# Self-attention output projection moved from plain fp32 to the three-product float32r split, with its weight staging, head-turn drains and semaphores

A Trainium2 kernel in raw Bass, reviewed for correctness before it was run.

## The reference

~~~python
import numpy as np
import jax
import jax.numpy as jnp
def _softmax(x, axis=-1):
    return jax.nn.softmax(x, axis=axis)
def _gelu(x):
    return jax.nn.gelu(x, approximate=True)
def _silu(x):
    return jax.nn.silu(x)
def _sigmoid(x):
    return jax.nn.sigmoid(x)
def _layernorm(x, axis=-1, eps=1e-05):
    m = jnp.mean(x, axis=axis, keepdims=True)
    v = jnp.var(x, axis=axis, keepdims=True)
    return (x - m) / jnp.sqrt(v + eps)
def _scatter_add(tgt, idx, src, axis=0):
    return tgt.at[idx].add(src)
def _segment_sum(src, seg, n):
    return jax.ops.segment_sum(src, seg, n)
kernel_name = 'mk_decoder_preln_d1_seqx_r4_6592c0'
def setup_inputs(seed: int=0):
    np.random.seed(seed)
    _w = jnp.asarray
    def _rec_inputs():
        import jax
        import jax.numpy as jnp
        _rk = jax.random.key(seed)
        x = -0.0002928 + 1 * jax.random.normal(jax.random.fold_in(_rk, 1), (32, 100, 256), jnp.float32)
        _lenS = 100 - jax.random.randint(jax.random.fold_in(_rk, 7), (32,), 0, max(1, 100 // 4) + 1, jnp.int32)
        _lenS2 = 361 - jax.random.randint(jax.random.fold_in(_rk, 8), (32,), 0, max(1, 361 // 4) + 1, jnp.int32)
        _ctx_1024P = jax.random.normal(jax.random.fold_in(_rk, 11), (32, 16, 256), jnp.float32)
        _ctx_1024c = jax.random.dirichlet(jax.random.fold_in(_rk, 511), 0.3 * jnp.ones((16,), jnp.float32), (32, 361))
        _ctx_1024t = jnp.einsum('bsk,bkd->bsd', _ctx_1024c, _ctx_1024P)
        _ctx_1024t = _ctx_1024t * jax.lax.rsqrt(jnp.mean(jnp.square(_ctx_1024t)) + 1e-12) * 0.953939
        ctx_1024 = 4.13588e-05 + 0.999923 * (_ctx_1024t + 0.3 * jax.random.normal(jax.random.fold_in(_rk, 611), (32, 361, 256), jnp.float32))
        _validS = jnp.arange(100)[None, :] < _lenS[:, None]
        _validS2 = jnp.arange(361)[None, :] < _lenS2[:, None]
        _causal = jnp.tril(jnp.ones((100, 100), dtype=bool))
        mask_Bx1x1xS2_if1 = jnp.where(jnp.ones((32, 1, 1, 361), dtype=bool), 1, 0).astype(jnp.int32)
        return (x, ctx_1024, mask_Bx1x1xS2_if1)
    x, ctx_1024, mask_Bx1x1xS2_if1 = _rec_inputs()
    def _L0_attn_setup():
        import jax, jax.numpy as jnp
        import numpy as np
        N_HEADS = 16
        HIDDEN = 256
        HEAD_DIM = 64
        BSZ = 4
        SEQ = 256
        SCALE = HEAD_DIM ** (-0.5)
        key = jax.random.key(seed)
        k_x, k_q, k_k, k_v, k_o = jax.random.split(key, 5)
        s = HIDDEN ** (-0.5)
        return {'x': jax.random.normal(k_x, (BSZ, SEQ, HIDDEN), dtype=jnp.float32), 'wq': jax.random.normal(k_q, (N_HEADS * HEAD_DIM, HIDDEN), dtype=jnp.float32) * s, 'wk': jax.random.normal(k_k, (N_HEADS * HEAD_DIM, HIDDEN), dtype=jnp.float32) * s, 'wv': jax.random.normal(k_v, (N_HEADS * HEAD_DIM, HIDDEN), dtype=jnp.float32) * s, 'wo': jax.random.normal(k_o, (HIDDEN, N_HEADS * HEAD_DIM), dtype=jnp.float32) * s}
    _L0_attn_all = _L0_attn_setup()
    _L0_attn_in = {k: v for k, v in _L0_attn_all.items() if k in ('wq', 'wk', 'wv', 'wo')}
    del _L0_attn_all
    def _L0_xattn_setup():
        import jax, jax.numpy as jnp
        import numpy as np
        D_MODEL = 256
        NUM_HEADS = 16
        HEAD_DIM = D_MODEL // NUM_HEADS
        def _split_heads(x):
            B, L, _ = x.shape
            return x.reshape(B, L, NUM_HEADS, HEAD_DIM).transpose(0, 2, 1, 3)
        key = jax.random.key(seed)
        ks = jax.random.split(key, 12)
        B, Lq, Lkv = (4, 256, 512)
        s = 1.0 / np.sqrt(D_MODEL)
        inp = {'decoder_hidden': jax.random.normal(ks[0], (B, Lq, D_MODEL), jnp.float32), 'encoder_hidden': jax.random.normal(ks[1], (B, Lkv, D_MODEL), jnp.float32), 'encoder_mask': jnp.ones((B, 1, 1, Lkv), jnp.int32), 'Wq': jax.random.normal(ks[2], (D_MODEL, D_MODEL), jnp.float32) * s, 'bq': jnp.zeros((D_MODEL,), jnp.float32), 'Wk': jax.random.normal(ks[3], (D_MODEL, D_MODEL), jnp.float32) * s, 'bk': jnp.zeros((D_MODEL,), jnp.float32), 'Wv': jax.random.normal(ks[4], (D_MODEL, D_MODEL), jnp.float32) * s, 'bv': jnp.zeros((D_MODEL,), jnp.float32), 'Wo': jax.random.normal(ks[5], (D_MODEL, D_MODEL), jnp.float32) * s, 'bo': jnp.zeros((D_MODEL,), jnp.float32)}
        return inp
    _L0_xattn_all = _L0_xattn_setup()
    _L0_xattn_in = {k: v for k, v in _L0_xattn_all.items() if k in ('Wq', 'bq', 'Wk', 'bk', 'Wv', 'bv', 'Wo', 'bo')}
    del _L0_xattn_all
    def _L0_ffn_setup():
        import jax, jax.numpy as jnp
        import numpy as np
        E = 8
        EPS = 1e-05
        key = jax.random.key(seed)
        ks = jax.random.split(key, 6)
        d, f = (256, 1024)
        B, S = (2, 256)
        x = jax.random.normal(ks[0], (B, S, d), dtype=jnp.float32)
        c = jax.random.normal(ks[1], (d, E), dtype=jnp.float32)
        q, _ = jnp.linalg.qr(c)
        centroids = (0.1 * q.T).astype(jnp.float32)
        w1 = jax.random.normal(ks[2], (E, d, f), dtype=jnp.float32) / np.sqrt(d).astype(np.float32)
        b1 = jnp.zeros((E, f), dtype=jnp.float32)
        w2 = jax.random.normal(ks[3], (E, f, d), dtype=jnp.float32) * 0.02
        b2 = jnp.zeros((E, d), dtype=jnp.float32)
        gamma = jnp.ones((E, d), dtype=jnp.float32)
        beta = jnp.zeros((E, d), dtype=jnp.float32)
        return dict(x=x, centroids=centroids, w1=w1, b1=b1, w2=w2, b2=b2, gamma=gamma, beta=beta)
    _L0_ffn_all = _L0_ffn_setup()
    _L0_ffn_in = {k: v for k, v in _L0_ffn_all.items() if k in ('centroids', 'w1', 'b1', 'w2', 'b2', 'gamma', 'beta')}
    del _L0_ffn_all
    return {'x': x, 'ctx_1024': ctx_1024, 'mask_Bx1x1xS2_if1': mask_Bx1x1xS2_if1, 'L0_attn_wq': _L0_attn_in['wq'], 'L0_attn_wk': _L0_attn_in['wk'], 'L0_attn_wv': _L0_attn_in['wv'], 'L0_attn_wo': _L0_attn_in['wo'], 'L0_xattn_Wq': _L0_xattn_in['Wq'], 'L0_xattn_bq': _L0_xattn_in['bq'], 'L0_xattn_Wk': _L0_xattn_in['Wk'], 'L0_xattn_bk': _L0_xattn_in['bk'], 'L0_xattn_Wv': _L0_xattn_in['Wv'], 'L0_xattn_bv': _L0_xattn_in['bv'], 'L0_xattn_Wo': _L0_xattn_in['Wo'], 'L0_xattn_bo': _L0_xattn_in['bo'], 'L0_ffn_centroids': _L0_ffn_in['centroids'], 'L0_ffn_w1': _L0_ffn_in['w1'], 'L0_ffn_b1': _L0_ffn_in['b1'], 'L0_ffn_w2': _L0_ffn_in['w2'], 'L0_ffn_b2': _L0_ffn_in['b2'], 'L0_ffn_gamma': _L0_ffn_in['gamma'], 'L0_ffn_beta': _L0_ffn_in['beta']}
def reference(x, ctx_1024, mask_Bx1x1xS2_if1, L0_attn_wq, L0_attn_wk, L0_attn_wv, L0_attn_wo, L0_xattn_Wq, L0_xattn_bq, L0_xattn_Wk, L0_xattn_bk, L0_xattn_Wv, L0_xattn_bv, L0_xattn_Wo, L0_xattn_bo, L0_ffn_centroids, L0_ffn_w1, L0_ffn_b1, L0_ffn_w2, L0_ffn_b2, L0_ffn_gamma, L0_ffn_beta):
    import jax
    import jax.numpy as jnp
    def _L0_attn_ref(x, wq, wk, wv, wo):
        import jax, jax.numpy as jnp
        import numpy as np
        N_HEADS = 16
        HIDDEN = 256
        HEAD_DIM = 64
        BSZ = 4
        SEQ = 256
        SCALE = HEAD_DIM ** (-0.5)
        bsz, seqlen, _ = x.shape
        xq = jnp.einsum('bsh,oh->bso', x, wq)
        xk = jnp.einsum('bsh,oh->bso', x, wk)
        xv = jnp.einsum('bsh,oh->bso', x, wv)
        xq = xq.reshape(bsz, N_HEADS, seqlen, HEAD_DIM)
        xk = xk.reshape(bsz, N_HEADS, seqlen, HEAD_DIM)
        xv = xv.reshape(bsz, N_HEADS, seqlen, HEAD_DIM)
        scores = jnp.einsum('bhid,bhjd->bhij', xq, xk) * SCALE
        scores = jax.nn.softmax(scores, axis=-1)
        out = jnp.einsum('bhij,bhjd->bhid', scores, xv)
        out = out.reshape(bsz, seqlen, N_HEADS * HEAD_DIM)
        return jnp.einsum('bso,ho->bsh', out, wo)
    def _L0_xattn_ref(decoder_hidden, encoder_hidden, encoder_mask, Wq, bq, Wk, bk, Wv, bv, Wo, bo):
        import jax, jax.numpy as jnp
        import numpy as np
        D_MODEL = 256
        NUM_HEADS = 16
        HEAD_DIM = D_MODEL // NUM_HEADS
        def _split_heads(x):
            B, L, _ = x.shape
            return x.reshape(B, L, NUM_HEADS, HEAD_DIM).transpose(0, 2, 1, 3)
        B, Lq, _ = decoder_hidden.shape
        q = _split_heads(decoder_hidden @ Wq.T + bq)
        k = _split_heads(encoder_hidden @ Wk.T + bk)
        v = _split_heads(encoder_hidden @ Wv.T + bv)
        scale = 1.0 / np.sqrt(HEAD_DIM).astype(np.float32)
        scores = jnp.einsum('bhqd,bhkd->bhqk', q, k) * scale
        scores = jnp.where(encoder_mask == 0, jnp.float32(-jnp.inf), scores)
        attn = jax.nn.softmax(scores, axis=-1)
        out = jnp.einsum('bhqk,bhkd->bhqd', attn, v)
        out = out.transpose(0, 2, 1, 3).reshape(B, Lq, D_MODEL)
        return out @ Wo.T + bo
    def _L0_ffn_ref(x, centroids, w1, b1, w2, b2, gamma, beta):
        import jax, jax.numpy as jnp
        import numpy as np
        E = 8
        EPS = 1e-05
        B, S, d = x.shape
        feats = x.reshape(-1, d)
        aff = feats @ centroids.T
        eid = jnp.argmax(aff, axis=1)
        mu = jnp.mean(feats, axis=-1, keepdims=True)
        var = jnp.var(feats, axis=-1, keepdims=True)
        xhat = (feats - mu) * jax.lax.rsqrt(var + EPS)
        out = jnp.zeros_like(feats)
        for e in range(E):
            mask = (eid == e).astype(feats.dtype)[:, None]
            h = xhat * gamma[e] + beta[e]
            y = feats + jax.nn.relu(h @ w1[e] + b1[e]) @ w2[e] + b2[e]
            alpha = jax.nn.sigmoid(feats @ centroids[e])[:, None]
            out = out + mask * (alpha * y + (1.0 - alpha) * feats)
        return out.reshape(B, S, d)
    x = x + _L0_attn_ref(_layernorm(x, axis=-1), L0_attn_wq, L0_attn_wk, L0_attn_wv, L0_attn_wo)
    x = x + _L0_xattn_ref(_layernorm(x, axis=-1), ctx_1024, mask_Bx1x1xS2_if1, L0_xattn_Wq, L0_xattn_bq, L0_xattn_Wk, L0_xattn_bk, L0_xattn_Wv, L0_xattn_bv, L0_xattn_Wo, L0_xattn_bo)
    x = x + _L0_ffn_ref(_layernorm(x, axis=-1), L0_ffn_centroids, L0_ffn_w1, L0_ffn_b1, L0_ffn_w2, L0_ffn_b2, L0_ffn_gamma, L0_ffn_beta)
    return x
_drawn_inputs = setup_inputs
def setup_inputs(seed=0):
    import zlib
    import numpy as np
    out = dict(_drawn_inputs(seed))
    spreads = {'L0_xattn_bq': (0.0, 0.289),
     'L0_xattn_bk': (0.0, 0.8),
     'L0_xattn_bv': (0.0, 0.1),
     'L0_xattn_bo': (0.0, 0.1),
     'L0_ffn_b1': (0.0, 0.709),
     'L0_ffn_b2': (0.0, 0.328),
     'L0_ffn_gamma': (1.0, 0.6),
     'L0_ffn_beta': (0.0, 0.734)}
    factors = {}
    for name, (base, spread) in spreads.items():
        noise = np.random.default_rng([zlib.crc32(name.encode()), seed]).standard_normal(out[name].shape)
        drawn = base * np.exp(spread * noise) if base else spread * noise
        out[name] = jnp.asarray(drawn.astype(out[name].dtype))
    for name, factor in factors.items():
        out[name] = (out[name] * factor).astype(out[name].dtype)
    return out
~~~

## The kernel before

This version passed the check below.

Parts that the change does not touch are left out, as marked.

~~~python
from contextlib import ExitStack
import concourse.bass as bass
from concourse import mybir
F32 = mybir.dt.float32
F32R = mybir.dt.float32r
I32 = mybir.dt.int32
U32 = mybir.dt.uint32
ALU = mybir.AluOpType
ACT = mybir.ActivationFunctionType
AX_X = mybir.AxisListType.X
B, S, D = 32, 100, 256
KD = D // 128
EPS = 1e-5
H1, HD1 = 16, 64
O1 = H1 * HD1
QUAD = 4
QUADS = B // QUAD
QT_TOK = QUAD * S
GH = 4
GB = H1 // GH
GQ = QUAD * GB
ROWS = S * O1 // HD1
NT = O1 // 128
# ... lines 24 to 26 left out
KT = [121, 121, 119]
KT0 = [0, 121, 242]
HG = 8
NEG = -1.0e30
E, F = 8, 1024
NF = F // 128
T = 256
TILES = (B * S + E * (T - 1)) // T
SLOTS = TILES * T
ROWW = D + 1
NO_TOKEN = 100000.0
def split3(pe, out, hi_l, lo_l, hi_r, lo_r, first, last):
    pe.matmul(out, hi_l, lo_r, start=first, stop=False)
    pe.matmul(out, lo_l, hi_r, start=False, stop=False)
    return pe.matmul(out, hi_l, hi_r, start=False, stop=last)
def constants(nc, c):
    with nc.semaphore("pool_step") as pool_step, nc.Block() as block:
        @block.gpsimd
        def _(pool):
# ... lines 46 to 54 left out
            pool.affine_select(out=c.ident[:], in_=c.ident[:], compare_op=ALU.not_equal, fill=1.0, base=0,
                               pattern=[[-1, 128]], channel_multiplier=1).then_inc(pool_step, 1)
            pool.affine_select(out=c.neg_ident[:], in_=c.neg_ident[:], compare_op=ALU.not_equal, fill=-1.0, base=0,
                               pattern=[[-1, 128]], channel_multiplier=1).then_inc(pool_step, 1)
            pool.affine_select(out=c.before[:], in_=c.before[:], compare_op=ALU.is_gt, fill=0.0, base=0,
                               pattern=[[1, S]], channel_multiplier=-1).then_inc(pool_step, 1)
            pool.affine_select(out=c.head_of[:], in_=c.head_of[:], compare_op=ALU.is_ge, fill=0.0, base=0,
                               pattern=[[-HD2, HG]], channel_multiplier=1).then_inc(pool_step, 1)
            pool.wait_ge(pool_step, 12)
            pool.affine_select(out=c.head_of[:], in_=c.head_of[:], compare_op=ALU.is_ge, fill=0.0, base=HD2 - 1,
                               pattern=[[HD2, HG]], channel_multiplier=-1).then_inc(pool_step, 1)
        @block.vector
# ... lines 67 to 76 left out
    if isinstance(b, int):
        return tensor[:, b, cols]
    return tensor[:, bass.ds(b, 1), cols].rearrange("p b d -> p (b d)")
def self_attention(nc, c, x, wqkT, wvT, woT, v_dram, xs):
    with ExitStack() as ctx:
        def sb(name, shape, dt=F32):
            return ctx.enter_context(nc.sbuf_tensor(name, shape, dt))
        def psum(name, shape, dt=F32):
            return ctx.enter_context(nc.psum_tensor(name, shape, dt))
        def sem(name):
            return ctx.enter_context(nc.semaphore(name))
        w_stage = sb("w_stage", [128, 2, KD, O1])
        w_hi = sb("w_hi", [128, 3, KD, O1], F32R)
        w_lo = sb("w_lo", [128, 3, KD, O1], F32R)
        wo_sb = sb("wo_sb", [128, NT, D])
        stats = sb("stats", [S, QUAD, 6])
        mv = sb("mv", [S, QUAD, 2])
        var_eps = sb("var_eps", [S, QUAD])
        rstd = sb("rstd", [S, QUAD])
        xn = sb("xn", [S, QUAD, D])
        x_hi = sb("x_hi", [128, KD, QT_TOK], F32R)
        x_lo = sb("x_lo", [128, KD, QT_TOK], F32R)
        q_t = sb("q_t", [128, 2, ROWS])
        k_t = sb("k_t", [128, 2, ROWS])
        v_tok = sb("v_tok", [S, QUAD, O1])
        v_ext = sb("v_ext", [S, QUAD, H1, HD1 + 1])
        row_max = sb("row_max", [S, 2, GH])
        diag = sb("diag", [S, 2, GH, S], F32R)
        probs = sb("probs", [S, 2, GH * S])
        recip = sb("recip", [S, 2, GH])
        o_norm = sb("o_norm", [S, 2, GH * HD1])
        o_t = sb("o_t", [128, 2, ROWS // 2])
        ps_p = [psum(f"ps_p{i}", [128, 512]) for i in range(2)]
        ps_s = [psum(f"ps_s{i}", [128, 512]) for i in range(2)]
        ps_t = [psum(f"ps_t{i}", [128, 512]) for i in range(2)]
        ps_o = [psum("ps_o", [128, 512]), ps_p[1]]
        ps_ot = psum("ps_ot", [128, 512])
        ps_y = [ps_p[0], ps_ot]
        dve_passed = sem("dve_passed_a")
        pool_passed = sem("pool_passed_a")
        x_first = sem("x_first")
        x_loaded = sem("x_loaded")
        w_loaded = [sem(f"w_loaded{i}") for i in range(3)]
        w_hi_ready = sem("w_hi_ready")
        w_lo_ready = sem("w_lo_ready")
        wo_loaded = sem("wo_loaded")
        ones_ready = sem("ones_ready")
        stats_ready = sem("stats_ready")
        mv_ready = sem("mv_ready")
        eps_added = sem("eps_added")
        rstd_ready = sem("rstd_ready")
        xn_ready = sem("xn_ready")
        filled = sem("filled")
        drained_act = sem("drained_act")
        drained_dve = sem("drained_dve")
        v_stored = [sem(f"v_stored{i}") for i in range(QUAD)]
        v_loaded = [sem(f"v_loaded{i}") for i in range(QUAD)]
        scores_ready = sem("scores_ready")
# ... lines 135 to 140 left out
        o_ready = sem("o_ready")
        ot_ready = sem("ot_ready")
        ot_copied_act = sem("ot_copied_act")
        ot_copied_dve = sem("ot_copied_dve")
        y_ready = sem("y_ready")
        x1_ready = sem("x1_ready")
        FQ, FV = KD, KD + 2 * NT
        FILLS = FV + 2 * QUAD
# ... lines 149 to 152 left out
        ROUNDS = GQ // 2
        AHEAD = {ROUNDS + 1: FQ, ROUNDS + 2: FQ + 1}
        TAIL = 3
        def batch_of(g):
            return 2 * (g // (2 * GB)) + g % 2
        def quarter_of(g):
            return g % (2 * GB) // 2
        def in_round(r):
            return (2 * r, 2 * r + 1) if 0 <= r < ROUNDS else ()
        def last_round_of_pair(r):
            return 0 <= r < ROUNDS and r % GB == GB - 1
        def spread(copy, f, a):
            t, dst = (f - FQ) // 2, (q_t if (f - FQ) % 2 == 0 else k_t)
            src = bank(f)[64 * a:64 * a + 64, 0:QT_TOK].rearrange("p (i s) -> p i s", s=S)
            for odd in range(2):
                out = dst[64 * odd:64 * odd + 64, :, :].rearrange("p i (s c) -> p i s c", c=H1)[:, :, :, 2 * t + a]
                ins = copy(out, src[:, odd::2, :])
            return ins
        def copy_ot(copy, g, a):
            src = ps_ot[64 * a:64 * a + 64, 2 * S * (g % 2):2 * S * (g % 2 + 1)].rearrange("p (w k two) -> p w k two", w=2, two=2)
            for odd in range(2):
                base = quarter_of(g) * GH * S // 2
                out = o_t[64 * odd:64 * odd + 64, g % 2, base:base + GH * S // 2].rearrange(
                    "p (w a k) -> p w a k", w=2, a=2)[:, :, a, :]
                ins = copy(out, src[:, :, :, odd])
            return ins
        block = ctx.enter_context(nc.Block())
        @block.sync
        def _(sp):
            for q in range(QUADS):
                sp.dma_start(c.x[:, QUAD * q:QUAD * (q + 1), 0:D],
                             x[QUAD * q:QUAD * (q + 1)].rearrange("b s d -> s b d")
                             ).then_inc(x_loaded if q else x_first, 16)
            sp.dma_start(wo_sb[:], woT.rearrange("(t p) n -> p t n", p=128)).then_inc(wo_loaded, 16)
            sp.wait_ge(wo_loaded, 16)
            sp.dma_start(xs.rearrange("(k p) d -> p k d", p=128),
                         c.empty[:].unsqueeze(1).to_broadcast([128, SLOTS // 128, ROWW])).then_inc(c.xs_cleared, 16)
            with sp.Fori(0, QUADS) as q:
                for pair in (0, 2):
                    for i in (pair, pair + 1):
                        sp.wait_ge(drained_act, q * FILLS + (FV + 2 * i + 2))
                        sp.wait_ge(drained_dve, q * FILLS + (FV + 2 * i + 2))
                        sp.dma_start(v_dram[bass.ds(q * QUAD + i, 1)].rearrange("b s n -> s (b n)"),
                                     v_tok[:, i, :]).then_inc(v_stored[i], 16)
                    for i in (pair, pair + 1):
                        sp.wait_ge(v_stored[i], q * 16 + 16)
                        sp.dma_start(v_ext[:, i, :, 0:HD1],
                                     v_dram[bass.ds(q * QUAD + i, 1)].rearrange(
                                         "b s n -> (b s n)").rearrange(
                                         "(h j d) -> j h d", j=S, d=HD1)).then_inc(v_loaded[i], 16)
        @block.scalar
        def _(act):
            for i, w in enumerate((wqkT[:, 0:O1], wqkT[:, O1:2 * O1], wvT)):
                if i >= 2:
                    act.wait_ge(w_lo_ready, i - 1)
                act.dma_start(w_stage[:, i % 2], w.rearrange("(k p) n -> p k n", p=128)).then_inc(w_loaded[i], 16)
                if i == 0:
                    continue
                act.wait_ge(w_loaded[i - 1], 16)
                act.copy(w_hi[:, i - 1], w_stage[:, (i - 1) % 2]).then_inc(w_hi_ready, 1)
            act.wait_ge(w_loaded[2], 16)
            act.copy(w_hi[:, 2], w_stage[:, 0]).then_inc(w_hi_ready, 1)
            def leading_bits(q):
                for k in range(KD):
                    act.wait_ge(filled, q * FILLS + (k + 1))
                    act.copy(x_hi[:, k], bank(k)[:, 0:QT_TOK]).then_inc(drained_act, 1)
            def heads_out(q, f):
                act.wait_ge(filled, q * FILLS + (f + 1))
                spread(act.copy, f, 0).then_inc(drained_act, 1)
            def quad(q, last):
                for f in range(FQ + 2, FV):
                    heads_out(q, f)
                for r in range(-1, ROUNDS + TAIL):
                    for f in values_in(r):
                        i, v = (f - FV) // 2, (f - FV) % 2
                        act.wait_ge(filled, q * FILLS + (f + 1))
                        act.copy(v_tok[0:64, i, 512 * v:512 * (v + 1)], bank(f)[0:64, :]).then_inc(drained_act, 1)
                    if r == ROUNDS and not last:
                        leading_bits(q + 1)
                    if r in AHEAD and not last:
                        heads_out(q + 1, AHEAD[r])
                    for g in in_round(r - 1):
                        act.wait_ge(shifted_ready, q * GQ + (g + 1))
                        if g >= 2:
                            act.wait_ge(pv_ready, q * GQ + (g - 1))
                        act.activation(probs[:, g % 2], ps_t[g % 2][0:S, 0:GH * S], ACT.Exp,
                                       scale=HD1 ** -0.5).then_inc(probs_ready, 1)
                    for g in in_round(r - 2):
                        act.wait_ge(ot_ready, q * GQ + (g - g % 2 + 2))
                        if g == 2 * GB:
                            act.wait_ge(y_ready, q * QUAD + 2)
                        copy_ot(act.copy, g, 0).then_inc(ot_copied_act, 1)
            leading_bits(0)
            for f in AHEAD.values():
                heads_out(0, f)
            with act.Fori(0, QUADS - 1) as q:
                quad(q, False)
            quad(QUADS - 1, True)
        @block.gpsimd
        def _(pool):
            pool.memset(v_ext[:, :, :, HD1:HD1 + 1], 1.0).then_inc(ones_ready, 1)
            def inverse_root(q):
                pool.wait_ge(mv_ready, q * QUAD + QUAD)
                pool.sem_inc(pool_passed, 1)
# ... lines 257 to 260 left out
            def quad(q, last):
                for g in range(GQ):
                    pool.wait_ge(max_ready, q * GQ + (g + 1))
                    if g >= 2:
                        pool.wait_ge(shifted_ready, q * GQ + (g - 1))
                    pool.tensor_tensor(diag[:, g % 2],
                                       c.neg_ident[0:S, 0:S].unsqueeze(1).to_broadcast([S, GH, S]),
                                       row_max[:, g % 2].unsqueeze(2).to_broadcast([S, GH, S]),
                                       ALU.mult).then_inc(diag_ready, 1)
                    if g == 7 and not last:
                        inverse_root(q + 1)
            with pool.Fori(0, QUADS - 1) as q:
                quad(q, False)
            quad(QUADS - 1, True)
        @block.vector
        def _(dve):
            def moments(q):
# ... lines 278 to 281 left out
                for i in range(QUAD):
                    dve.bn_aggr(mv[:, i], stats[:, i]).then_inc(mv_ready, 1)
            def low_bits(i):
                dve.wait_ge(w_hi_ready, i + 1)
                dve.tensor_tensor(w_lo[:, i], w_stage[:, i % 2], w_hi[:, i].bitcast(F32),
                                  ALU.subtract).then_inc(w_lo_ready, 1)
            dve.wait_ge(x_first, 16)
            moments(0)
            low_bits(0)
            def normalize(q):
                dve.wait_ge(rstd_ready, q + 1)
                for i in range(QUAD):
                    dve.tensor_scalar(xn[:, i], at_batch(c.x, q * QUAD + i, slice(0, D)), mv[:, i, 0:1],
                                      rstd[:, i:i + 1], ALU.subtract, ALU.mult).then_inc(xn_ready, 1)
            normalize(0)
            low_bits(1)
            low_bits(2)
            dve.wait_ge(x_loaded, 16 * (QUADS - 1))
            def trailing_bits(q):
                for k in range(KD):
                    dve.wait_ge(drained_act, q * FILLS + (k + 1))
                    dve.tensor_tensor(x_lo[:, k], bank(k)[:, 0:QT_TOK], x_hi[:, k].bitcast(F32),
                                      ALU.subtract).then_inc(drained_dve, 1)
            def heads_out(q, f):
                dve.wait_ge(filled, q * FILLS + (f + 1))
                spread(dve.tensor_copy, f, 1).then_inc(drained_dve, 1)
            def quad(q, last):
                for f in range(FQ + 2, FV):
                    heads_out(q, f)
                for r in range(-1, ROUNDS + TAIL):
                    for g in in_round(r):
                        dve.wait_ge(scores_ready, q * GQ + (g + 1))
                        if g >= 2:
                            dve.wait_ge(diag_ready, q * GQ + (g - 1))
                        dve.reduce_max(row_max[:, g % 2], ps_s[g % 2][0:S, 0:GH * S].rearrange(
                            "p (h j) -> p h j", h=GH), AX_X).then_inc(max_ready, 1)
                    for f in values_in(r):
                        i, v = (f - FV) // 2, (f - FV) % 2
# ... lines 320 to 322 left out
                    for g in in_round(r - 2):
                        dve.wait_ge(pv_ready, q * GQ + (g + 1))
                        o = ps_o[g % 2][0:S, 0:GH * (HD1 + 1)].rearrange("p (h d) -> p h d", h=GH)
                        dve.reciprocal(recip[:, g % 2], o[:, :, HD1]).then_inc(recip_ready, 1)
                        dve.wait_ge(recip_ready, q * GQ + (g + 1))
                        if g >= 2:
                            dve.wait_ge(ot_ready, q * GQ + (g - 1))
                        dve.tensor_tensor(o_norm[:, g % 2].rearrange("p (h d) -> p h d", h=GH), o[:, :, 0:HD1],
                                          recip[:, g % 2].unsqueeze(2).to_broadcast([S, GH, HD1]),
                                          ALU.mult).then_inc(o_ready, 1)
                    if r == ROUNDS and not last:
                        trailing_bits(q + 1)
                    if r in AHEAD and not last:
                        heads_out(q + 1, AHEAD[r])
                    for g in in_round(r - 3):
                        if last_round_of_pair(r - 3):
                            i = batch_of(g)
                            dve.wait_ge(y_ready, q * QUAD + (i - i % 2 + 2))
                            xb = at_batch(c.x, q * QUAD + i, slice(0, D))
                            dve.tensor_tensor(xb, ps_y[i // 2][0:S, D * (i % 2):D * (i % 2 + 1)], xb,
                                              ALU.add).then_inc(x1_ready, 1)
                    for g in in_round(r - 2):
                        dve.wait_ge(ot_ready, q * GQ + (g - g % 2 + 2))
                        if g == 2 * GB:
                            dve.wait_ge(y_ready, q * QUAD + 2)
                        copy_ot(dve.tensor_copy, g, 1).then_inc(ot_copied_dve, 1)
                    if r == 3 and not last:
                        moments(q + 1)
                    if r == 5 and not last:
                        normalize(q + 1)
            trailing_bits(0)
            for f in AHEAD.values():
                heads_out(0, f)
            with dve.Fori(0, QUADS - 1) as q:
                quad(q, False)
            quad(QUADS - 1, True)
        @block.tensor
        def _(pe):
# ... lines 361 to 368 left out
            def heads_in(q, f):
# ... lines 370 to 375 left out
                for k in range(KD):
                    ins = split3(pe, bank(f)[:, 0:QT_TOK], w_hi[:, qk, k, 128 * t:128 * (t + 1)],
                                 w_lo[:, qk, k, 128 * t:128 * (t + 1)], x_hi[:, k], x_lo[:, k],
                                 k == 0, k == KD - 1)
                ins.then_inc(filled, 1)
            def quad(q, last):
                for f in range(FQ + 2, FV):
                    heads_in(q, f)
                def values(f):
                    i, v = (f - FV) // 2, (f - FV) % 2
                    pe.wait_ge(drained_act, q * FILLS + (f - 1))
                    pe.wait_ge(drained_dve, q * FILLS + (f - 1))
                    if f == FV and isinstance(q, int) and q == 0:
                        pe.wait_ge(w_lo_ready, 3)
                        pe.wait_ge(wo_loaded, 16)
                    for k in range(KD):
                        ins = split3(pe, bank(f)[0:S, :], x_hi[:, k, S * i:S * (i + 1)],
                                     x_lo[:, k, S * i:S * (i + 1)], w_hi[:, 2, k, 512 * v:512 * (v + 1)],
                                     w_lo[:, 2, k, 512 * v:512 * (v + 1)], k == 0, k == KD - 1)
                    ins.then_inc(filled, 1)
                def head(src, g, h):
                    i = batch_of(g)
                    lo, r = 64 * (i % 2), (quarter_of(g) * GH + h) * S
                    return src[lo:lo + 64, i // 2, r:r + S]
                for r in range(-1, ROUNDS + TAIL):
                    pair = in_round(r)
                    if r == 0:
                        pe.wait_ge(drained_act, q * FILLS + FV)
                        pe.wait_ge(drained_dve, q * FILLS + FV)
                    if pair and r >= 1:
                        pe.wait_ge(max_ready, q * GQ + 2 * r)
                    for h in range(GH):
                        for g in pair:
                            ins = pe.matmul(ps_s[g % 2][0:S, S * h:S * (h + 1)], head(q_t, g, h), head(k_t, g, h),
                                            start=True, stop=True)
                            if h == GH - 1:
                                ins.then_inc(scores_ready, 1)
                    for f in values_in(r):
# ... lines 414 to 417 left out
                    for g in in_round(r - 2):
                        i = batch_of(g)
                        if quarter_of(g) == 0:
                            pe.wait_ge(v_loaded[i], q * 16 + 16)
                        pe.wait_ge(probs_ready, q * GQ + (g + 1))
                        if g >= 2:
                            pe.wait_ge(o_ready, q * GQ + (g - 1))
                        for h in range(GH):
                            ins = pe.matmul(ps_o[g % 2][0:S, (HD1 + 1) * h:(HD1 + 1) * (h + 1)],
                                            probs[:, g % 2, S * h:S * (h + 1)],
                                            v_ext[:, i, quarter_of(g) * GH + h, :], start=True, stop=True)
                        ins.then_inc(pv_ready, 1)
                    if r == ROUNDS and not last:
                        pe.wait_ge(max_ready, q * GQ + GQ)
                        turn_x(q + 1)
                    if r in AHEAD and not last:
                        if AHEAD[r] % 2 == 0:
                            pe.wait_ge(x1_ready, q * QUAD + 2)
                        else:
                            pe.wait_ge(o_ready, q * GQ + GQ)
                        heads_in(q + 1, AHEAD[r])
                    pair = in_round(r - 1)
                    if pair and r >= 2:
                        pe.wait_ge(probs_ready, q * GQ + 2 * (r - 1))
                    for h in range(GH):
                        for g in pair:
                            pe.matmul(ps_t[g % 2][0:S, S * h:S * (h + 1)], head(k_t, g, h), head(q_t, g, h),
                                      start=(h == 0), stop=False, skip_group_check=True)
                    for g in pair:
                        pe.wait_ge(diag_ready, q * GQ + (g + 1))
                        pe.matmul(ps_t[g % 2][0:S, 0:GH * S], c.ones_r[0:S, 0:S],
                                  diag[:, g % 2].rearrange("p h j -> p (h j)"), start=False, stop=True,
                                  skip_group_check=True).then_inc(shifted_ready, 1)
                    for g in in_round(r - 3):
                        if last_round_of_pair(r - 3):
                            i = batch_of(g)
                            pe.wait_ge(ot_copied_act, q * GQ + (2 * (r - 3) + 2))
                            pe.wait_ge(ot_copied_dve, q * GQ + (2 * (r - 3) + 2))
                            if i >= 2:
                                pe.wait_ge(x1_ready, q * QUAD + 2)
                            heads = o_t[:, i % 2, :].rearrange("p (s t) -> p t s", t=NT)
                            for t in range(NT):
                                ins = pe.matmul(ps_y[i // 2][0:S, D * (i % 2):D * (i % 2 + 1)], heads[:, t, :],
                                                wo_sb[:, t, :], start=(t == 0), stop=(t == NT - 1))
                            ins.then_inc(y_ready, 1)
                    for g in in_round(r - 2):
                        pe.wait_ge(o_ready, q * GQ + (g + 1))
                        if g == 0:
                            reach(pe, x1_ready, q * QUAD)
                        if g >= 2:
                            pe.wait_ge(ot_copied_act, q * GQ + (g - g % 2))
                            pe.wait_ge(ot_copied_dve, q * GQ + (g - g % 2))
                        for w in range(2):
                            ins = pe.transpose(ps_ot[:, 2 * S * (g % 2) + S * w:2 * S * (g % 2) + S * (w + 1)],
                                               o_norm[:, g % 2, 128 * w:128 * (w + 1)], c.ident[0:S, 0:S])
                        ins.then_inc(ot_ready, 1)
            turn_x(0)
            pe.wait_ge(w_lo_ready, 2)
            for f in AHEAD.values():
                heads_in(0, f)
            quad(0, False)
            with pe.Fori(1, QUADS - 1) as q:
                quad(q, False)
            quad(QUADS - 1, True)
def paired(eng, emit):
    emit(0, 0, False)
# ... lines 484 to 491 left out
def cross_attention(nc, c, ctx_in, mask, maskT, wq, wk, wv, wo, bq, bk, bv, bo):
    with ExitStack() as ctx:
        def sb(name, shape, dt=F32):
            return ctx.enter_context(nc.sbuf_tensor(name, shape, dt))
        def psum(name, shape, dt=F32):
            return ctx.enter_context(nc.psum_tensor(name, shape, dt))
        def sem(name):
            return ctx.enter_context(nc.semaphore(name))
        KP = KT[0]
# ... lines 501 to 588 left out
        ACT_OF = {0: 1, 1: 2, XT: 3, Q0: 4, K0: 5, K0 + 1: 6}
        DVE_OF = {0: 1, 1: 2, K0: 3, K0 + 1: 4, V0: 5, V0 + 1: 6, V0 + 2: 7}
        NA, ND = len(ACT_OF), len(DVE_OF)
# ... lines 592 to 601 left out
        def _(sp):
            for dst, src in ((wk_st, wk), (wv_st, wv), (wq_sb, wq), (wo_sb, wo)):
                sp.dma_start(dst[:], src.rearrange("(k p) n -> p k n", p=128)).then_inc(w_loaded, 16)
            sp.dma_start(bq_sb[:], bq).then_inc(w_loaded, 16)
            sp.dma_start(bk_sb[:], bk).then_inc(w_loaded, 16)
            sp.dma_start(bv_sb[:], bv.rearrange("(o n) -> o n", o=1).to_broadcast([KP, D])).then_inc(w_loaded, 16)
            sp.dma_start(bo_sb[:], bo.rearrange("(o n) -> o n", o=1).to_broadcast([S, D])).then_inc(w_loaded, 16)
            sp.wait_ge(key_mask_cleared, 1)
            for kt in range(3):
# ... lines 611 to 626 left out
        def _(pool):
# ... lines 628 to 632 left out
            pool.wait_ge(mask_t_loaded, 48)
            pool.wait_ge(w_loaded, 16 * 8)
            pool.tensor_scalar(key_bias[:], mask_t[:], 0.0, NEG, ALU.is_equal, ALU.mult).then_inc(key_mask_ready, 1)
            pool.wait_ge(key_mask_ready, 1)
# ... lines 637 to 690 left out
        def _(act):
            act.wait_ge(w_loaded, 16 * 8)
            act.copy(wk_hi[:], wk_st[:]).then_inc(w_hi_ready, 1)
            act.copy(wv_hi[:], wv_st[:]).then_inc(w_hi_ready, 1)
            act.wait_ge(key_mask_ready, 2)
            def context(pb, pp):
                for k in range(KD):
                    act.wait_ge(filled, pb * FILLS + (k + 1))
                    act.copy(c_hi[:, k, 0:S2], bank(pp, k)[:, 0:S2]).then_inc(drained_act, 1)
            def x_turned(pb, pp):
                act.wait_ge(filled, pb * FILLS + (XT + 1))
                act.copy(x_t[:], bank(pp, XT)[:, 0:KD * S]).then_inc(drained_act, 1)
            def queries(pb, pp):
                act.wait_ge(filled, pb * FILLS + (Q0 + 1))
# ... lines 705 to 723 left out
            def raw_out(b):
                act.wait_ge(pv_ready, b * 4 + 4)
                act.copy(o_raw[:], ps_o[:, 0:4 * S]).then_inc(raw_copied, 1)
            def turned_out(b):
                act.wait_ge(ot_ready, b + 1)
                act.copy(o_t[:], ps_f[:, 0:KD * S]).then_inc(ot_copied, 1)
            context(0, 0)
            x_turned(0, 0)
# ... lines 732 to 760 left out
        def _(dve):
            for j, (hi, lo, st) in enumerate(((wk_hi, wk_lo, wk_st), (wv_hi, wv_lo, wv_st))):
                dve.wait_ge(w_hi_ready, j + 1)
                dve.tensor_tensor(lo[:], st[:], hi[:].bitcast(F32), ALU.subtract).then_inc(w_lo_ready, 1)
            def norm_stats(pb):
                dve.bn_stats(stats[:], at_batch(c.x, pb, slice(0, D))).then_inc(stats_ready, 1)
# ... lines 767 to 773 left out
            def context(pb, pp):
                for k in range(KD):
                    dve.wait_ge(drained_act, pb * NA + ACT_OF[k])
                    dve.tensor_tensor(c_lo[:, k, 0:S2], bank(pp, k)[:, 0:S2], c_hi[:, k, 0:S2].bitcast(F32),
                                      ALU.subtract).then_inc(drained_dve, 1)
            def queries(pb, pp):
                dve.wait_ge(drained_act, pb * NA + ACT_OF[Q0])
                reach(dve, qd_ready, 4 * pb)
                dve.tensor_copy(q_hi[:].bitcast(F32R), q_b[:]).then_inc(q_split, 1)
                dve.wait_ge(q_split, 2 * pb + 1)
                dve.tensor_tensor(q_lo[:], q_b[:], q_hi[:], ALU.subtract).then_inc(q_split, 1)
            def keys(pb, pp):
                for g in range(KD):
                    dve.wait_ge(drained_act, pb * NA + ACT_OF[K0 + g])
                    dve.scalar_tensor_tensor(out=k_lo[:, pp, g], in0=bank(pp, K0 + g)[:, 0:S2E],
                                             scalar=bk_sb[:, g:g + 1], in1=k_hi[:, pp, g].bitcast(F32),
                                             op0=ALU.add, op1=ALU.subtract).then_inc(drained_dve, 1)
            def values(pb, pp):
                for kt in range(3):
# ... lines 793 to 818 left out
            def residual(b):
# ... lines 820 to 822 left out
                dve.tensor_tensor(xb, ps_f[0:S, 0:D], xb, ALU.add).then_inc(x2_ready, 1)
            dve.wait_ge(w_lo_ready, 2)
            norm_stats(0)
            normalize(0)
# ... lines 827 to 858 left out
        def _(pe):
            pe.wait_ge(w_loaded, 16 * 8)
            pe.wait_ge(w_hi_ready, 2)
            pe.wait_ge(w_lo_ready, 2)
            pe.wait_ge(pad_ready, 3)
            def context(pb, pp):
# ... lines 865 to 945 left out
            def turn_out(b):
                pe.wait_ge(o_ready, b + 1)
                for k in range(KD):
                    ins = pe.transpose(ps_f[:, S * k:S * (k + 1)], o_norm[:, 128 * k:128 * (k + 1)],
                                       c.ident[0:S, 0:S])
                ins.then_inc(ot_ready, 1)
            def project(b):
                pe.wait_ge(ot_copied, b + 1)
# ... lines 954 to 1019 left out
def route(nc, c, centT, xs):
    with ExitStack() as ctx:
        def sb(name, shape, dt=F32):
            return ctx.enter_context(nc.sbuf_tensor(name, shape, dt))
        def psum(name, shape, dt=F32):
            return ctx.enter_context(nc.psum_tensor(name, shape, dt))
        def sem(name):
            return ctx.enter_context(nc.semaphore(name))
        MAXT = (B * S + T - 1) // T
# ... lines 1029 to 1141 left out
        def _(dve):
# ... lines 1143 to 1170 left out
            def over_b(t):
                return t.unsqueeze(1).to_broadcast([S, B, E])
            dve.wait_ge(aff_copied, QUADS)
            dve.wait_ge(tables_ready, 6)
            link(dve.tensor_reduce(top[:], aff[:], AX_X, ALU.max))
# ... lines 1176 to 1210 left out
def experts(nc, c, xs, w1, w2, gamma, beta, b1, b2, centroids, out):
    with ExitStack() as ctx:
        def sb(name, shape, dt=F32):
            return ctx.enter_context(nc.sbuf_tensor(name, shape, dt))
        def psum(name, shape, dt=F32):
            return ctx.enter_context(nc.psum_tensor(name, shape, dt))
        def sem(name):
            return ctx.enter_context(nc.semaphore(name))
        NH = T // 128
# ... lines 1220 to 1286 left out
        def _(sp):
            def load_rows(j, p):
                reach(sp, xf_ready, j - 1)
                reach(sp, token_ready, j - 1)
                src = xs[j * T:(j + 1) * T, :] if isinstance(j, int) else xs[bass.ds(j * T, T), :]
                sp.dma_start(rows[:, p], src.rearrange("(t r) d -> r t d", r=128)).then_inc(rows_loaded[p], 16)
            load_rows(0, 0)
            sp.dma_start(gam[:], gamma).then_inc(tables, 16)
# ... lines 1295 to 1300 left out
            def load(j, p, last):
                e = expert_of(sp, j)
                reach(sp, y_filled, NH * (j - 1))
                sp.dma_start(w1_sb[:, p], w1[bass.ds(e, 1)].rearrange("o (k p) n -> p (o k) n", p=128)
                             ).then_inc(w_loaded[p], 16)
                sp.dma_start(w2_sb[:, p], w2[bass.ds(e, 1)].rearrange("o (k p) n -> p (o k) n", p=128)
                             ).then_inc(w_loaded[p], 16)
                if not last:
                    load_rows(j + 1, 1 - p)
# ... lines 1310 to 1367 left out
        def _(dve):
            dve.wait_ge(tables, 16 * 5)
            def moments(n, src):
                for t in range(NH):
                    dve.bn_stats(stats[:, t], src[:, t, 0:D]).then_inc(stats_ready, 1)
                dve.wait_ge(stats_ready, n * NH + NH)
                dve.sem_inc(dve_passed, 1)
                for t in range(NH):
                    dve.bn_aggr(mv[:, t], stats[:, t]).then_inc(mv_ready, 1)
            def normalize(n, dst, src, ready):
                dve.wait_ge(rstd_ready, n + 1)
                for t in range(NH):
# ... lines 1380 to 1443 left out
        def _(pe):
# ... lines 1445 to 1453 left out
            def step(j, p, last):
                pe.wait_ge(w_loaded[p], (j - p) * 16 + 32)
                pe.wait_ge(h_in_ready, j + 1)
                for f in range(NF):
# ... lines 1458 to 1473 left out
def build(nc, ins, out):
    c = Shared()
    with ExitStack() as ctx:
        def sb(name, shape, dt=F32):
            return ctx.enter_context(nc.sbuf_tensor(name, shape, dt))
# ... lines 1479 to 1486 left out
        v_dram = nc.dram_tensor("v_rows", (B, S, O1), F32, kind="Internal").ap()
        xs = nc.dram_tensor("routed_rows", (SLOTS, ROWW), F32, kind="Internal").ap()
        c.tile_expert = sb("tile_expert", [1, TILES + 1], I32)
        c.empty = sb("empty", [128, ROWW])
        c.xs_cleared = ctx.enter_context(nc.semaphore("xs_cleared"))
# ... lines 1492 to 1498 left out
def kernel(**inputs):
# ... lines 1500 to 1531 left out
    for name, v in lay.items():
        v = _np.ascontiguousarray(v)
        arrays[f"in_{name}"] = v
        ins[name] = nc.dram_tensor(f"in_{name}", v.shape, _mybir.dt.from_np(v.dtype), kind="ExternalInput").ap()
    out = nc.dram_tensor("out_0", (B, S, D), F32, kind="ExternalOutput").ap()
# ... lines 1537 to 1540 left out
~~~

## The change

The output projection of the self-attention phase becomes three float32r products per contraction tile, as the Q, K and V projections already are, instead of one fp32 matmul. `woT` becomes a fourth weight passing through the two-slot `w_stage`, giving `w_hi[:, 3]` and `w_lo[:, 3]`. The turned heads in `ps_ot` are split the same way: ScalarE rounds each part into `o_hi`, and VectorE follows part by part, writing the remainder into `o_lo`. The copy semaphores now count four parts per group, and TensorE waits only on the VectorE count, which implies the ScalarE one.

~~~diff
--- before.py
+++ after.py
@@ -85,11 +85,10 @@
             return ctx.enter_context(nc.psum_tensor(name, shape, dt))
         def sem(name):
             return ctx.enter_context(nc.semaphore(name))
         w_stage = sb("w_stage", [128, 2, KD, O1])
-        w_hi = sb("w_hi", [128, 3, KD, O1], F32R)
-        w_lo = sb("w_lo", [128, 3, KD, O1], F32R)
-        wo_sb = sb("wo_sb", [128, NT, D])
+        w_hi = sb("w_hi", [128, 4, KD, O1], F32R)
+        w_lo = sb("w_lo", [128, 4, KD, O1], F32R)
         stats = sb("stats", [S, QUAD, 6])
         mv = sb("mv", [S, QUAD, 2])
         var_eps = sb("var_eps", [S, QUAD])
         rstd = sb("rstd", [S, QUAD])
@@ -104,9 +103,10 @@
         diag = sb("diag", [S, 2, GH, S], F32R)
         probs = sb("probs", [S, 2, GH * S])
         recip = sb("recip", [S, 2, GH])
         o_norm = sb("o_norm", [S, 2, GH * HD1])
-        o_t = sb("o_t", [128, 2, ROWS // 2])
+        o_hi = sb("o_hi", [128, 2, ROWS // 2], F32R)
+        o_lo = sb("o_lo", [128, 2, ROWS // 2], F32R)
         ps_p = [psum(f"ps_p{i}", [128, 512]) for i in range(2)]
         ps_s = [psum(f"ps_s{i}", [128, 512]) for i in range(2)]
         ps_t = [psum(f"ps_t{i}", [128, 512]) for i in range(2)]
         ps_o = [psum("ps_o", [128, 512]), ps_p[1]]
@@ -115,12 +115,11 @@
         dve_passed = sem("dve_passed_a")
         pool_passed = sem("pool_passed_a")
         x_first = sem("x_first")
         x_loaded = sem("x_loaded")
-        w_loaded = [sem(f"w_loaded{i}") for i in range(3)]
+        w_loaded = [sem(f"w_loaded{i}") for i in range(4)]
         w_hi_ready = sem("w_hi_ready")
         w_lo_ready = sem("w_lo_ready")
-        wo_loaded = sem("wo_loaded")
         ones_ready = sem("ones_ready")
         stats_ready = sem("stats_ready")
         mv_ready = sem("mv_ready")
         eps_added = sem("eps_added")
@@ -167,25 +166,25 @@
             for odd in range(2):
                 out = dst[64 * odd:64 * odd + 64, :, :].rearrange("p i (s c) -> p i s c", c=H1)[:, :, :, 2 * t + a]
                 ins = copy(out, src[:, odd::2, :])
             return ins
-        def copy_ot(copy, g, a):
-            src = ps_ot[64 * a:64 * a + 64, 2 * S * (g % 2):2 * S * (g % 2 + 1)].rearrange("p (w k two) -> p w k two", w=2, two=2)
-            for odd in range(2):
-                base = quarter_of(g) * GH * S // 2
-                out = o_t[64 * odd:64 * odd + 64, g % 2, base:base + GH * S // 2].rearrange(
-                    "p (w a k) -> p w a k", w=2, a=2)[:, :, a, :]
-                ins = copy(out, src[:, :, :, odd])
-            return ins
+        def turned_parts(g):
+            for a in range(2):
+                src = ps_ot[64 * a:64 * a + 64, 2 * S * (g % 2):2 * S * (g % 2 + 1)].rearrange(
+                    "p (w k two) -> p w k two", w=2, two=2)
+                for odd in range(2):
+                    base = quarter_of(g) * GH * S // 2
+                    hi, lo = (t[64 * odd:64 * odd + 64, g % 2, base:base + GH * S // 2].rearrange(
+                        "p (w a k) -> p w a k", w=2, a=2)[:, :, a, :] for t in (o_hi, o_lo))
+                    yield src[:, :, :, odd], hi, lo
         block = ctx.enter_context(nc.Block())
         @block.sync
         def _(sp):
             for q in range(QUADS):
                 sp.dma_start(c.x[:, QUAD * q:QUAD * (q + 1), 0:D],
                              x[QUAD * q:QUAD * (q + 1)].rearrange("b s d -> s b d")
                              ).then_inc(x_loaded if q else x_first, 16)
-            sp.dma_start(wo_sb[:], woT.rearrange("(t p) n -> p t n", p=128)).then_inc(wo_loaded, 16)
-            sp.wait_ge(wo_loaded, 16)
+            sp.wait_ge(x_loaded, 16 * (QUADS - 1))
             sp.dma_start(xs.rearrange("(k p) d -> p k d", p=128),
                          c.empty[:].unsqueeze(1).to_broadcast([128, SLOTS // 128, ROWW])).then_inc(c.xs_cleared, 16)
             with sp.Fori(0, QUADS) as q:
                 for pair in (0, 2):
@@ -201,18 +200,19 @@
                                          "b s n -> (b s n)").rearrange(
                                          "(h j d) -> j h d", j=S, d=HD1)).then_inc(v_loaded[i], 16)
         @block.scalar
         def _(act):
-            for i, w in enumerate((wqkT[:, 0:O1], wqkT[:, O1:2 * O1], wvT)):
+            for i, w in enumerate((wqkT[:, 0:O1], wqkT[:, O1:2 * O1], wvT, woT)):
                 if i >= 2:
                     act.wait_ge(w_lo_ready, i - 1)
-                act.dma_start(w_stage[:, i % 2], w.rearrange("(k p) n -> p k n", p=128)).then_inc(w_loaded[i], 16)
-                if i == 0:
-                    continue
-                act.wait_ge(w_loaded[i - 1], 16)
-                act.copy(w_hi[:, i - 1], w_stage[:, (i - 1) % 2]).then_inc(w_hi_ready, 1)
-            act.wait_ge(w_loaded[2], 16)
-            act.copy(w_hi[:, 2], w_stage[:, 0]).then_inc(w_hi_ready, 1)
+                act.dma_start(w_stage[:, i % 2].rearrange("p k n -> p (k n)").rearrange(
+                    "p (k n) -> p k n", n=w.shape[1]), w.rearrange("(k p) n -> p k n", p=128)
+                              ).then_inc(w_loaded[i], 16)
+                if i >= 1:
+                    act.wait_ge(w_loaded[i - 1], 16)
+                    act.copy(w_hi[:, i - 1], w_stage[:, (i - 1) % 2]).then_inc(w_hi_ready, 1)
+            act.wait_ge(w_loaded[3], 16)
+            act.copy(w_hi[:, 3], w_stage[:, 1]).then_inc(w_hi_ready, 1)
             def leading_bits(q):
                 for k in range(KD):
                     act.wait_ge(filled, q * FILLS + (k + 1))
                     act.copy(x_hi[:, k], bank(k)[:, 0:QT_TOK]).then_inc(drained_act, 1)
@@ -240,9 +240,10 @@
                     for g in in_round(r - 2):
                         act.wait_ge(ot_ready, q * GQ + (g - g % 2 + 2))
                         if g == 2 * GB:
                             act.wait_ge(y_ready, q * QUAD + 2)
-                        copy_ot(act.copy, g, 0).then_inc(ot_copied_act, 1)
+                        for src, hi, _ in turned_parts(g):
+                            act.copy(hi, src).then_inc(ot_copied_act, 1)
             leading_bits(0)
             for f in AHEAD.values():
                 heads_out(0, f)
             with act.Fori(0, QUADS - 1) as q:
@@ -295,8 +296,9 @@
                                       rstd[:, i:i + 1], ALU.subtract, ALU.mult).then_inc(xn_ready, 1)
             normalize(0)
             low_bits(1)
             low_bits(2)
+            low_bits(3)
             dve.wait_ge(x_loaded, 16 * (QUADS - 1))
             def trailing_bits(q):
                 for k in range(KD):
                     dve.wait_ge(drained_act, q * FILLS + (k + 1))
@@ -341,12 +343,13 @@
                             xb = at_batch(c.x, q * QUAD + i, slice(0, D))
                             dve.tensor_tensor(xb, ps_y[i // 2][0:S, D * (i % 2):D * (i % 2 + 1)], xb,
                                               ALU.add).then_inc(x1_ready, 1)
                     for g in in_round(r - 2):
-                        dve.wait_ge(ot_ready, q * GQ + (g - g % 2 + 2))
                         if g == 2 * GB:
                             dve.wait_ge(y_ready, q * QUAD + 2)
-                        copy_ot(dve.tensor_copy, g, 1).then_inc(ot_copied_dve, 1)
+                        for n, (src, hi, lo) in enumerate(turned_parts(g)):
+                            dve.wait_ge(ot_copied_act, q * 4 * GQ + (4 * g + n + 1))
+                            dve.tensor_tensor(lo, src, hi.bitcast(F32), ALU.subtract).then_inc(ot_copied_dve, 1)
                     if r == 3 and not last:
                         moments(q + 1)
                     if r == 5 and not last:
                         normalize(q + 1)
@@ -385,10 +388,9 @@
                     i, v = (f - FV) // 2, (f - FV) % 2
                     pe.wait_ge(drained_act, q * FILLS + (f - 1))
                     pe.wait_ge(drained_dve, q * FILLS + (f - 1))
                     if f == FV and isinstance(q, int) and q == 0:
-                        pe.wait_ge(w_lo_ready, 3)
-                        pe.wait_ge(wo_loaded, 16)
+                        pe.wait_ge(w_lo_ready, 4)
                     for k in range(KD):
                         ins = split3(pe, bank(f)[0:S, :], x_hi[:, k, S * i:S * (i + 1)],
                                      x_lo[:, k, S * i:S * (i + 1)], w_hi[:, 2, k, 512 * v:512 * (v + 1)],
                                      w_lo[:, 2, k, 512 * v:512 * (v + 1)], k == 0, k == KD - 1)
@@ -450,24 +452,24 @@
                                   skip_group_check=True).then_inc(shifted_ready, 1)
                     for g in in_round(r - 3):
                         if last_round_of_pair(r - 3):
                             i = batch_of(g)
-                            pe.wait_ge(ot_copied_act, q * GQ + (2 * (r - 3) + 2))
-                            pe.wait_ge(ot_copied_dve, q * GQ + (2 * (r - 3) + 2))
+                            pe.wait_ge(ot_copied_dve, q * 4 * GQ + 4 * (2 * (r - 3) + 2))
                             if i >= 2:
                                 pe.wait_ge(x1_ready, q * QUAD + 2)
-                            heads = o_t[:, i % 2, :].rearrange("p (s t) -> p t s", t=NT)
+                            hi, lo = (t[:, i % 2, :].rearrange("p (s t) -> p t s", t=NT) for t in (o_hi, o_lo))
+                            wo_hi, wo_lo = (w[:, 3].rearrange("p k n -> p (k n)").rearrange(
+                                "p (t n) -> p t n", n=D) for w in (w_hi, w_lo))
                             for t in range(NT):
-                                ins = pe.matmul(ps_y[i // 2][0:S, D * (i % 2):D * (i % 2 + 1)], heads[:, t, :],
-                                                wo_sb[:, t, :], start=(t == 0), stop=(t == NT - 1))
+                                ins = split3(pe, ps_y[i // 2][0:S, D * (i % 2):D * (i % 2 + 1)], hi[:, t, :],
+                                             lo[:, t, :], wo_hi[:, t, :], wo_lo[:, t, :], t == 0, t == NT - 1)
                             ins.then_inc(y_ready, 1)
                     for g in in_round(r - 2):
                         pe.wait_ge(o_ready, q * GQ + (g + 1))
                         if g == 0:
                             reach(pe, x1_ready, q * QUAD)
                         if g >= 2:
-                            pe.wait_ge(ot_copied_act, q * GQ + (g - g % 2))
-                            pe.wait_ge(ot_copied_dve, q * GQ + (g - g % 2))
+                            pe.wait_ge(ot_copied_dve, q * 4 * GQ + 4 * (g - g % 2))
                         for w in range(2):
                             ins = pe.transpose(ps_ot[:, 2 * S * (g % 2) + S * w:2 * S * (g % 2) + S * (w + 1)],
                                                o_norm[:, g % 2, 128 * w:128 * (w + 1)], c.ident[0:S, 0:S])
                         ins.then_inc(ot_ready, 1)
~~~

## The check

The check is the build for the chip, then a run in the instruction-level simulator with its race detector on. The run must end, and the outputs must be finite and agree with the reference within bounds. The ways it can end:

A. it passes
B. a data race: two accesses to the same memory (SBUF, PSUM or DRAM) that nothing orders, a PSUM bank conflict among them
C. a semaphore race: a wait that different increments can meet, or an increment or clear that is not ordered with a wait and can change what the wait sees
D. deadlock or hang: instructions wait on each other for ever, whether the build finds the cycle, the simulator stops, or the run times out
E. NaN or inf turns up in an output or on the way
F. wrong values: finite, but they differ from the reference by more than the check allows
G. a read of memory that was never written or still holds another tile's data, or an access out of bounds
H. the build refuses the kernel: no space, an operand or instruction that the hardware rules do not allow, or a check of the builder such as low-precision accumulation
I. the chip stops the program with an error

## The review, before the run

**PSUM bank `ps_ot` (least trust).** `ps_ot` is `[128, 512]` fp32, exactly one 2 KiB bank. Before, ScalarE read only partitions 0–63 (`copy_ot(act.copy, g, 0)`) and VectorE only 64–127, so the two drains used different quadrants.

Now both engines read all four parts. `turned_parts` yields (a, odd) = (0,0), (0,1), (1,0), (1,1), so n=0 and n=1 both read partitions 0–63, and n=2 and n=3 both read 64–127.

The only order from ScalarE to VectorE is `dve.wait_ge(ot_copied_act, q * 4 * GQ + (4 * g + n + 1))`. At q=0, g=0, n=0, VectorE starts once the count is 1. ScalarE has no wait between its four copies, so it is then issuing n=1.

VectorE n=0 and ScalarE n=1 therefore read the same bank and quadrants with nothing ordering them. The same holds for n=2 against n=3, and for the even group's remainders against the odd group's copies. Each access covers 100 elements per partition, so they overlap in time too.

The Trainium skill's PSUM page counts any two engines in one bank and quadrant as a collision, including two reads and including disjoint columns. The old code respects this: `v_tok[0:64, i, ...]` takes `bank(f)[0:64, :]`, a partition cut that saves ScalarE no columns. `trailing_bits(k)` waits for ScalarE's read of `bank(k)`, while ScalarE moves on to another bank. What remains open is whether the detector counts read against read.

**TensorE against the drains: safe.** Transposes for g≥2 wait `ot_copied_dve >= 64q + 4*(g - g%2)`. Each VectorE part follows its ScalarE part, so dropping the ScalarE wait is sound. ScalarE still waits for both transposes of a pair, and VectorE inherits that.

**Counts: safe.** There are 4 increments per group and 16 groups, so 64 per quad on each semaphore. The projection's `4 * (2 * (r - 3) + 2)` gives 32 at r=6 and 64 at r=10, matching the parts drained by rounds 5 and 9.

**`o_hi`/`o_lo` reuse: safe.** At g == 8 both writers wait `y_ready >= 4q + 2`. Across quads, the g=0 transpose waits on `x1_ready`, which follows all earlier projections.

**Weight staging: safe.** `woT` goes into slot 1 after `w_lo_ready >= 2`, so both readers of the second weight are finished. `low_bits(3)` reads slot 1 after `w_hi_ready >= 4`. TensorE waits `w_lo_ready >= 4` before the first values, well before any projection.

**Deadlock: none found.** VectorE's new dependence on ScalarE in round r needs exponentials of round r−1 and transposes of round r−2, neither of which needs VectorE's later work. At start-up, `low_bits(3)` precedes `trailing_bits(0)` and ScalarE finishes `w_hi[:, 3]` before `leading_bits(0)`.

**SP queue: safe.** `x_loaded` receives 7×16 = 112, matching `16 * (QUADS - 1)`.

**Layouts: safe.** The slot of 2048 words viewed with n=256 is `[128, 8, 256]` on both DMA sides and in `wo_hi`. Each part is `[64, 2, 50]` on source and both outputs, and the parts cover every column of `o_hi` and `o_lo`.

**Operands.** In the remainder, PSUM and SBUF inputs may start at partitions 64 and 0. The VectorE page's equal-start rule concerns SBUF inputs only, and there is one. The float32r stationary operand has step 8; no such use is visible elsewhere, a small build risk. The moving operand is contiguous with 256 columns.

**Space.** This phase's tensors total about 172.5 KB per partition. Shared tensors are about 36 KB if `c.x` is `[S, B, ROWW]`. The sum of about 208.5 KB is under the usable space of about 212,800 bytes, with some 4 KB left for constants not shown.

**Numerics.** Only the lo×lo product is dropped, as in the other projections. `start` falls on the first product of t=0 and `stop` on the last of t=7.

Chances: A 0.25, B 0.60, C 0.01, D 0.02, E 0.005, F 0.025, G 0.01, H 0.07, I 0.01.

Forecast: B.

## The result

The version failed with a data race.

~~~text
PsumBankConflict: PSUM bank conflict (core 0): DVE READ(ps_ot) and the earlier Activation READ(ps_ot) both use PSUM bank 7, partitions 0-31, and nothing orders them: the earlier instruction is Activation instruction #60 and engine DVE is only synchronized with Activation instructions through #55. Two engines may not access one 2048-byte PSUM bank within the same 32-partition quadrant at the same time, reads included and whether or not their bytes overlap (here partitions 0-63 on Activation and 0-63 on DVE): the bank is one single-ported RAM per partition and the hardware does not arbitrate. On trn2 the NEFF runs to completion and NRT reports TRAINIUM_NC_ERROR_TYPE_PSUM_COLLISION (NRT_EXEC_COMPLETED_WITH_ERR, code 1004), a colliding read can return corrupted data and a colliding Activation or DVE write is mostly dropped; measured for every pairing of a PE write, an Activation read or write and a DVE read or write in one block, clean across quadrants and across banks. Order the two with a semaphore wait, or put them on different banks. (neuron-cc's scheduler fences such pairs, in a pass concourse does not run; Tile serializes the accesses to each PSUM bank.)
Prior Instruction I-328 : ACT TensorCopy out=[dt.float32r@o_hi_set+103200:[[1600, 64], [100, 2], [1, 50]]] in=[dt.float32@ps_ot_set+201:[[512, 64], [2, 100]]]  update:S[ot_copied_act]++1
Current Instruction I-1020 : DVE TensorTensor wait:S[ot_copied_act]>=R[DVE_tmp_1017] out=[dt.float32r@o_lo_set:[[1600, 64], [100, 2], [1, 50]]] in=[dt.float32@ps_ot_set:[[512, 64], [2, 100]], dt.float32@o_hi_set:[[1600, 64], [100, 2], [1, 50]]] op=AluOpType.subtract  update:S[ot_copied_dve]++1
~~~

## The repair

A later version passed the same check. Against the failing version:

~~~diff
--- before.py
+++ after.py
@@ -340,20 +340,20 @@
                         if last_round_of_pair(r - 3):
                             i = batch_of(g)
                             dve.wait_ge(y_ready, q * QUAD + (i - i % 2 + 2))
                             xb = at_batch(c.x, q * QUAD + i, slice(0, D))
                             dve.tensor_tensor(xb, ps_y[i // 2][0:S, D * (i % 2):D * (i % 2 + 1)], xb,
                                               ALU.add).then_inc(x1_ready, 1)
                     for g in in_round(r - 2):
                         if g == 2 * GB:
                             dve.wait_ge(y_ready, q * QUAD + 2)
-                        for n, (src, hi, lo) in enumerate(turned_parts(g)):
-                            dve.wait_ge(ot_copied_act, q * 4 * GQ + (4 * g + n + 1))
+                        dve.wait_ge(ot_copied_act, q * 4 * GQ + 4 * (g - g % 2 + 2))
+                        for src, hi, lo in turned_parts(g):
                             dve.tensor_tensor(lo, src, hi.bitcast(F32), ALU.subtract).then_inc(ot_copied_dve, 1)
                     if r == 3 and not last:
                         moments(q + 1)
                     if r == 5 and not last:
                         normalize(q + 1)
             trailing_bits(0)
             for f in AHEAD.values():
                 heads_out(0, f)
             with dve.Fori(0, QUADS - 1) as q:
~~~

## Why

The fault is one wait and the loop around it in the VectorE drain: `for n, (src, hi, lo) in enumerate(turned_parts(g)):` followed by `dve.wait_ge(ot_copied_act, q * 4 * GQ + (4 * g + n + 1))`. The wait orders each remainder after the copy that made its `hi`. It says nothing about the copies ScalarE issues next, and those read the same PSUM bank.

ScalarE has no wait between parts, because `for src, hi, _ in turned_parts(g):` only increments. For a pair of groups it waits `ot_ready` until both are transposed, then runs eight copies: four for the even group and four for the odd. Parts 0 and 1 of each group read partitions 0–63 of `ps_ot`; parts 2 and 3 read 64–127. `ps_ot` is `[128, 512]` fp32, one bank, so both groups' columns lie in it.

The message can be decoded.

- The VectorE instruction reads `ps_ot` at offset 0 and writes `o_lo` at offset 0. That is an even group, first quarter, part 0.
- The ScalarE instruction reads `ps_ot` at 201 = 200 + 1, which is `g % 2 == 1`, `a = 0`, `odd = 1`. Its output offset is 103200 = 64·1600 + 800: partition 64, second half of `o_hi`, first quarter. That is part 1 of the odd group.
- First quarter leaves g = 0 with 1, or g = 8 with 9. Before part 0 of g = 8 in the first quad, ScalarE has already run 4 weight copies, 2 leading-bits copies, 4 + 28 head copies and 32 part copies. That is 70, more than 55, so the pair is g = 0 and g = 1 of the first quad.

From part 0 of g = 0 to part 1 of g = 1 is five ScalarE instructions, and 60 − 55 = 5. VectorE is "only synchronized with Activation instructions through #55", the copy its wait names. Instruction #60 is the last of the eight to read partitions 0–63; the two after it read 64–127. By the same code #56, part 1 of g = 0, was equally unordered with VectorE's part 0.

The version before had no such pair in this drain. `copy_ot(act.copy, g, 0)` read partitions 0–63 and `copy_ot(dve.tensor_copy, g, 1)` read 64–127, in different quadrants. The split into `o_hi` and `o_lo` makes both engines read every part.

The repair moves the wait in front of the parts and raises it: `dve.wait_ge(ot_copied_act, q * 4 * GQ + 4 * (g - g % 2 + 2))`. For g = 0 and g = 1 that is 8, every ScalarE copy of the pair. In this drain VectorE therefore first reads the bank for a pair when ScalarE has finished with that pair.

The other direction was already closed. ScalarE's next read waits `ot_ready` for the next pair. Those transposes wait `ot_copied_dve >= q * 4 * GQ + 4 * (g - g % 2)`, all VectorE parts of the previous pair. For g = 0 of a later quad, `reach(pe, x1_ready, q * QUAD)` stands before the transpose.

This cures the overlap rather than silencing the check, since it adds a real semaphore order. Dropping `enumerate` and `n` only follows from the moved wait. For the odd group the wait is already met and costs no order.

The price is that VectorE no longer follows ScalarE part by part. How much time that costs is not shown. An alternative that keeps part of the overlap, such as giving the two groups separate banks and waiting for all four copies of a group, is not run; the phase's PSUM tensors already take all eight banks.

## On a chip

Yes, where the two drains overlap in time it would do harm on a chip. The Trainium skill's page "PSUM — Partial Sum Buffer" reports that a ScalarE read and a VectorE read of one bank and 32-partition quadrant raised the collision error (status 1004) on 20 of 20 executes with overlapping streams, and that colliding reads mostly return wrong data; here that could corrupt `o_hi` or `o_lo`. That the two drains overlap in time on silicon is likely from the code but was not measured for this kernel.

## The review in hindsight

The review was right, and the deciding step was enumerating `turned_parts` and pairing each VectorE part with the ScalarE part still to come: "VectorE n=0 and ScalarE n=1 therefore read the same bank and quadrants with nothing ordering them." It then added "the even group's remainders against the odd group's copies", which covers the pair the tool named. Comparing with the old partition cut in `copy_ot` showed why the earlier kernel was clean.

It left open "whether the detector counts read against read" and kept 0.25 on a pass. The run settles that: the message says "reads included". The other places it closed (counts, layouts, space), and the float32r operand with step 8 that it left as a small build risk, are borne out as far as the check goes, since the later version keeps them and passes.

## What to carry to other kernels

When work once split by partition between ScalarE and VectorE becomes a two-step chain over the same PSUM data, check bank and quadrant ownership again. A wait for the producer's n-th item orders the data but not the producer's items n+1 onwards, and those can collide if they read the same bank and quadrant at the same time, even read against read at disjoint columns. Check that the second engine waits for every producer access to that bank and quadrant that it could meet, and that the producer's next batch in turn waits for the second engine; or check that what the two engines touch at one time lies in different banks or quadrants.
